# A change to a kernel

A Trainium2 kernel in raw Bass. Each change is traced through the code before it is run; then its result is given, and at the end why.

## The inputs

From the reference program:

~~~python
kernel_name = 'mk_flamingo_gated_d2_seqx_r8_d456e7'
~~~

The reference program's inputs, by name, type and shape:

~~~text
x: float32 [16, 64, 512]
ctx_4096: float32 [16, 64, 512]
g_xattn: float32 [2]
g_ffn: float32 [2]
L0_xattn_Wq: float32 [64, 64]
L0_xattn_bq: float32 [64]
L0_xattn_Wk: float32 [64, 64]
L0_xattn_bk: float32 [64]
L0_xattn_Wv: float32 [64, 64]
L0_xattn_bv: float32 [64]
L0_ffn_gate: float32 [8, 16]
L0_ffn_kernel: float32 [512, 512]
L0_ffn_bias: float32 [512]
L0_ffn_lora_A: float32 [16, 32, 512]
L0_ffn_lora_B: float32 [16, 512, 32]
L0_ffn_lora_A_shared: float32 [32, 512]
L0_ffn_lora_B_shared: float32 [512, 32]
L1_xattn_Wq: float32 [64, 64]
L1_xattn_bq: float32 [64]
L1_xattn_Wk: float32 [64, 64]
L1_xattn_bk: float32 [64]
L1_xattn_Wv: float32 [64, 64]
L1_xattn_bv: float32 [64]
L1_xattn_Wo: float32 [64, 64]
L1_xattn_bo: float32 [64]
L1_ffn_quantized_weights: int8 [512, 512]
L1_ffn_scale_values: float32 [4096, 1]
L1_ffn_bias: float32 [512]
~~~

## The kernel

This version passes the check below. Parts that the changes do not touch are left out, as marked.

~~~python
from contextlib import ExitStack
import concourse.bass as bass
from concourse import mybir
F32 = mybir.dt.float32
F32R = mybir.dt.float32r
I8 = mybir.dt.int8
I32 = mybir.dt.int32
ALU = mybir.AluOpType
ACT = mybir.ActivationFunctionType
AX = mybir.AxisListType
P = 128
C = 64
T = 512
NB = 16
PAIRS = NB * C // P
KC = T // P
H = 8
E = T // H
NL, R = 16, 32
QB_ = 64
EPS = 1e-5
Q1 = C + 1
def flamingo_two_layers(nc, a, out):
    with ExitStack() as ctx:
        def sb(name, shape, dt=F32):
            return ctx.enter_context(nc.sbuf_tensor(name, shape, dt))
        def ps(name, shape):
            return ctx.enter_context(nc.psum_tensor(name, shape, F32))
        def sem(name):
            return ctx.enter_context(nc.semaphore(name))
        scores = [ps("scores0", [P, 2, T]), ps("scores1", [P, 2, T])]
# ... lines 32 to 34 left out
        g6, g7 = gen[:, 0, :], gen[:, 1, :]
# ... lines 36 to 38 left out
        tg = sb("tg", [P, 4])
        GX0, GX1, GF0, GF1 = range(4)
# ... lines 41 to 47 left out
        diag_t = sb("diag_t", [P, 5, P])
        V0, WQ, WK, WV, WO = range(5)
        bv0_col = sb("bv0_col", [P, 1])
        bq1_row = sb("bq1_row", [P, 2, C])
        bk1_row = sb("bk1_row", [P, 2, C])
        bv1_col = sb("bv1_col", [P, 1])
        bo_col = sb("bo_col", [P, 1])
# ... lines 55 to 81 left out
        x_ln = sb("x_ln", [P, T])
        x_res = sb("x_res", [P, T])
# ... lines 84 to 93 left out
        x1 = sb("x1", [P, T])
# ... lines 95 to 99 left out
        ctx1 = sb("ctx1", [P, T])
# ... lines 101 to 103 left out
        x2 = sb("x2", [P, T])
        k1t = sb("k1t", [P, KC, P])
        q1t = sb("q1t", [P, KC, P])
        v1 = sb("v1", [P, T])
        head_max = sb("head_max", [P, H])
        shifted = sb("shifted", [P, H, E])
        prob1 = sb("prob1", [P, H, E])
        head_sum = sb("head_sum", [P, H])
        head_rec = sb("head_rec", [P, H])
        prob1t = sb("prob1t", [P, H, E])
        heads = sb("heads", [P, T])
        x3 = sb("x3", [P, T])
        x3b = sb("x3b", [P, T])
        yt_hi = sb("yt_hi", [P, KC, P], F32R)
        yt_lo = sb("yt_lo", [P, KC, P], F32R)
        x4 = sb("x4", [P, T])
        w_small = sem("w_small")
        w_ffn0 = sem("w_ffn0")
        w_lora = sem("w_lora")
# ... lines 123 to 152 left out
        x_ln_in = sem("x_ln_in")
        x_res_in = sem("x_res_in")
        ctx2_in = sem("ctx2_in")
        ctx1_in = sem("ctx1_in")
        stored = sem("stored")
# ... lines 158 to 161 left out
        ln_done = [sem(f"ln_done{i}") for i in range(4)]
        ca_done = sem("ca_done")
        cb_hi_done = sem("cb_hi_done")
        cb_lo_done = sem("cb_lo_done")
# ... lines 166 to 174 left out
        exp_done = sem("exp_done")
        v0_ready = sem("v0_ready")
# ... lines 177 to 181 left out
        x1_done = sem("x1_done")
        k1_ready = sem("k1_ready")
        k1_done = sem("k1_done")
        v1_ready = sem("v1_ready")
        v1_done = sem("v1_done")
        xt_ready = sem("xt_ready")
        xt_hi_done = sem("xt_hi_done")
# ... lines 189 to 199 left out
        p1_done = sem("p1_done")
        hsum_done = sem("hsum_done")
        hrec_done = sem("hrec_done")
        pt_ready = sem("pt_ready")
        pt_done = sem("pt_done")
        o1_ready = sem("o1_ready")
        heads_done = sem("heads_done")
        wo_ready = sem("wo_ready")
        x3_done = sem("x3_done")
        x3b_done = sem("x3b_done")
        yt_ready = sem("yt_ready")
        yt_hi_done = sem("yt_hi_done")
        yt_lo_done = sem("yt_lo_done")
        f1_ready = sem("f1_ready")
        x4_done = sem("x4_done")
        N_SMALL, N_LORA, N_FFN1 = 21, 6, 3
        x_rows = a["x"].rearrange("b c t -> (b c) t")
        c_rows = a["ctx_4096"].rearrange("b c t -> (b c) t")
        o_rows = out.rearrange("b c t -> (b c) t")
        def rows_of(dram, p):
            return dram[bass.ds(p * P, P), :]
        def whole(ap):
            return ap.rearrange("p a b -> p (a b)")
        block = ctx.enter_context(nc.Block())
        def passed(eng):
            eng.sem_inc(waits_passed, 1)
        def run(eng, before, step):
            before()
            step(0, True, False, False)
            step(1, True, True, False)
            with eng.Fori(2, PAIRS - 1) as t:
                step(t, True, True, True)
            step(PAIRS - 1, True, True, True, last=True)
            step(PAIRS, False, True, True)
            step(PAIRS + 1, False, False, True)
        @block.sync
        def _(sp):
            def load_ctx2(p):
                for k in range(2):
                    sp.dma_start(ctx2[C * k:C * k + C],
                                 rows_of(c_rows, p).rearrange("(b c) t -> c b t", b=2)).then_inc(ctx2_in, 16)
            def before():
                sp.sem_inc(stored, 16)
# ... lines 243 to 248 left out
                sp.dma_start(lora_b[:], a["L0_ffn_lora_B"].rearrange("n (a o) r -> (n a) o r", a=PAIRS)).then_inc(w_lora, 16)
                sp.dma_start(share_a[:], a["L0_ffn_lora_A_shared"]).then_inc(w_lora, 16)
                sp.dma_start(share_b[:], a["L0_ffn_lora_B_shared"].rearrange("(k p) r -> p k r", p=P)).then_inc(w_lora, 16)
                sp.dma_start(gate_t[:], a["L0_ffn_gate"].rearrange("b n -> n b"), allow_slow_non_contiguous=True).then_inc(w_lora, 16)
                sp.dma_start(low_b[C:Q1], a["L0_ffn_bias"].unsqueeze(0).unsqueeze(0).broadcast_to([1, PAIRS, T])).then_inc(w_lora, 16)
                sp.dma_start(q_words[:], a["L1_ffn_quantized_weights"].rearrange("(k p) i -> p k i", p=P)).then_inc(w_ffn1, 16)
                sp.dma_start(q_scale[:], a["L1_ffn_scale_values"].rearrange("(k p j) u -> p k (j u)", p=P, k=KC)).then_inc(w_ffn1, 16)
                sp.dma_start(b1_row[:], a["L1_ffn_bias"].partition_broadcast(P)).then_inc(w_ffn1, 16)
            def step(t, A, B, Cc, last=False):
                if A and B:
                    sp.wait_ge(x1_done, t)
                    sp.dma_start(x_res[:], rows_of(x_rows, t)).then_inc(x_res_in, 16)
                if A and not last:
                    sp.wait_ge(cb_lo_done, t + 1)
                    sp.wait_ge(ca_done, t + 1)
                    sp.wait_ge(cb_hi_done, t + 1)
                    load_ctx2(t + 1)
                if A:
                    if B:
                        sp.wait_ge(v1_ready, t)
                    sp.dma_start(ctx1[:], rows_of(c_rows, t)).then_inc(ctx1_in, 16)
                if A and not last:
                    sp.wait_ge(ln_done[0], t + 1)
                    sp.dma_start(x_ln[:], rows_of(x_rows, t + 1)).then_inc(x_ln_in, 16)
                if Cc:
                    sp.wait_ge(x4_done, t - 1)
                    sp.dma_start(rows_of(o_rows, t - 2), x4[:]).then_inc(stored, 16)
            run(sp, before, step)
            sp.wait_ge(stored, 16 * (PAIRS + 1))
        @block.scalar
        def _(act):
            def before():
                def load(dst, src):
                    act.dma_start(dst, src).then_inc(w_small, 16)
                for k in range(2):
                    load(wq_twice[:, k, :], a["L0_xattn_Wq"])
# ... lines 285 to 303 left out
            def prepare_ffn0():
                act.wait_ge(w_ffn0, 16 * KC)
                nc.scalar.activation(kern_hi[:], kern[:], ACT.Copy).then_inc(kern_hi_done, 1)
                for k in range(KC):
                    act.wait_ge(ae_ready, k + 1)
                    nc.scalar.activation(ae_hi[:, :, k, :], gen[:, k % 2, 0:PAIRS * R].rearrange("p (b r) -> p b r", b=PAIRS),
                                         ACT.Copy).then_inc(ae_hi_done, 1)
                act.wait_ge(sh_ready, 1)
                nc.scalar.activation(low_a_hi[:, :, R:2 * R], g6[:, 0:P].rearrange("p (k r) -> p k r", k=KC),
                                     ACT.Copy).then_inc(ae_hi_done, 1)
            def prepare_ffn1():
                for k in range(KC):
                    act.wait_ge(w1_ready, k + 1)
                    nc.scalar.activation(w1_hi[:, k, :], gen[:, k % 2, :], ACT.Copy).then_inc(w1_hi_done, 1)
            def split_ctx(p):
                act.wait_ge(ctx2_in, p * 32 + 32)
                if not (isinstance(p, int) and p == 0):
                    act.wait_ge(tr_ready, p * 4)
                nc.scalar.activation(cb[:], ctx2[:], ACT.Copy).then_inc(cb_hi_done, 1)
                nc.scalar.activation(ca[0:C], ctx2[0:C], ACT.Copy).then_inc(ca_done, 1)
            def exponentials(t, b, g):
                act.wait_ge(tr_ready, t * 4 + (2 * b + g + 1))
                nc.scalar.activation(prob[:, b, 2 * g:2 * g + 2, :], scores[g][:], ACT.Exp).then_inc(exp_done, 1)
            def step(t, A, B, Cc, last=False):
                if A:
                    for b in range(2):
                        act.wait_ge(qk_ready, t * 2 + (b + 1))
                        if isinstance(t, int) and t == 0:
                            act.wait_ge(m_done, 2)
                        nc.scalar.activation(qa[:, b, :], (bank_a, bank_b)[b][0:Q1, :], ACT.Identity,
                                             bias=qk_bias[:]).then_inc(qa_done, 1)
                    for b in range(2):
                        act.wait_ge(qa_done, t * 2 + (b + 1))
                        nc.scalar.activation(qb[C:P, b, :], qa[0:C, b, :].bitcast(F32), ACT.Copy).then_inc(qb_hi_done, 1)
                if isinstance(t, int) and t == 0:
                    act.wait_ge(w_small, 16 * (N_SMALL + 4))
                if B:
                    act.wait_ge(v1_ready, t)
                    nc.scalar.activation(v1[:], g7, ACT.Identity, bias=bv1_col[:]).then_inc(v1_done, 1)
                    act.wait_ge(xt_ready, t)
                    nc.scalar.activation(whole(xt_hi[:]), g6, ACT.Copy).then_inc(xt_hi_done, 1)
                    act.wait_ge(low_ready, t)
                    nc.scalar.activation(low[0:C, :], g7[0:C, 0:P], ACT.Copy).then_inc(low_done, 1)
                if Cc:
                    act.wait_ge(yt_ready, t - 1)
                    nc.scalar.activation(whole(yt_hi[:]), g7, ACT.Copy).then_inc(yt_hi_done, 1)
                if A:
                    for b in range(2):
                        for g in range(2):
                            if b == 0 and g == 1:
                                act.wait_ge(v0_ready, t + 1)
                                nc.scalar.activation(v0[:, :, :, 0:C], bank_a[:].rearrange("p (k b c) -> p k b c", k=KC, b=2),
                                                     ACT.Copy).then_inc(v0_done, 1)
                            exponentials(t, b, g)
                    if not last:
                        split_ctx(t + 1)
                if B:
                    act.wait_ge(shift_done, t)
                    nc.scalar.activation(prob1[:], shifted[:], ACT.Exp, scale=float(E) ** -0.5).then_inc(p1_done, 1)
                    act.wait_ge(pt_ready, t)
                    pt = gen[0:E].rearrange("e g (h d) -> e (g h) d", d=P)
                    for b in range(2):
                        nc.scalar.activation(prob1t[C * b:C * b + C], pt[:, :, C * b:C * b + C],
                                             ACT.Copy).then_inc(pt_done, 1)
                if isinstance(t, int) and t == 0:
                    prepare_ffn0()
                    prepare_ffn1()
            run(act, before, step)
        @block.tensor
        def _(pe):
# ... lines 374 to 423 left out
            def make_qk(t):
# ... lines 425 to 430 left out
                for b in range(2):
                    to = (bank_a, bank_b)[b][0:Q1, :]
                    mm(to, m_hi[:], cb[:, b, :], start=True, stop=False)
                    mm(to, m_lo[:], ca[0:C, b, :], start=False, stop=True).then_inc(qk_ready, 1)
            def natural(t, b, g):
                pe.wait_ge(qa_done, t * 2 + (b + 1))
                if b == 0 and g == 0 and isinstance(t, int) and t == 0:
                    pe.wait_ge(diag_done, 5)
                elif b == 0 and not (isinstance(t, int) and t == 0):
                    if g == 0:
                        pe.wait_ge(exp_done, t * 4 - 1)
                    else:
                        pe.wait_ge(x1_done, t)
                elif b == 1:
                    pe.wait_ge(max_done, t * 4 + (g + 1))
                for j in range(2):
                    c = 2 * g + j
                    last = mm(scores[g][:, j, :], qa[:, b, c * P:c * P + P], ca[:, b, :], start=True, stop=True)
                last.then_inc(nat_ready, 1)
# ... lines 450 to 458 left out
            def transposed(t, b, g):
                pe.wait_ge(row_done, t * 2 + (b + 1))
                pe.wait_ge(qb_lo_done, t * 2 + (b + 1))
                pe.wait_ge(qb_hi_done, t * 2 + (b + 1))
                if b == 0:
                    pe.wait_ge(max_done, t * 4 + (g + 3))
                else:
                    pe.wait_ge(exp_done, t * 4 + (g + 1))
                for j in range(2):
                    c = 2 * g + j
                    mm(scores[g][:, j, :], ca[:, b, c * P:c * P + P], qa[:, b, :], start=True, stop=False)
                    last = mm(scores[g][:, j, :], cb[:, b, c * P:c * P + P], qb[:, b, :], start=False, stop=True)
                last.then_inc(tr_ready, 1)
# ... lines 472 to 478 left out
            def values(t, b, s, chunks):
                pe.wait_ge(exp_done, t * 4 + (2 * b + s + 1))
                pe.wait_ge(v0_done, t + 1)
                pe.wait_ge(row_done, t * 2 + 2)
                for c in chunks:
                    at = ((c % 2) * 2 + b) * Q1
                    for k in (2 * s, 2 * s + 1):
                        last = mm((bank_a, bank_b)[c // 2][:, at:at + Q1], prob[:, b, k, c * P:c * P + P], v0[:, k, b, :],
                                  start=(b == 0 and k == 0 and c % 2 == 0),
                                  stop=(b == 1 and k == KC - 1 and c % 2 == 1))
                return last
            def turn_att(t):
                for c in range(KC):
                    if c % 2 == 0:
                        pe.wait_ge(att_done, t * 2 - (1 - c // 2))
                    if c == 0:
                        pe.wait_ge(exp_done, t * 4)
                    last = nc.tensor.transpose(scores[1][:, 0, c * P:c * P + P], att_t[:, c].rearrange("p b c -> p (b c)"),
                                               ident[:])
                last.then_inc(att_turned, 1)
            def make_k1(t):
                pe.wait_ge(ctx1_in, t * 16)
                if isinstance(t, int) and t == 1:
                    pe.wait_ge(w1_lo_done, KC)
                for c in range(KC):
                    last = mm(g7[:, c * P:c * P + P], ctx1[:, c * P:c * P + P], diag_t[:, WK, :], start=True, stop=True)
                last.then_inc(k1_ready, 1)
            def make_v1(t):
                pe.wait_ge(k1_done, t)
                mm(g7, diag_t[:, WV, :], ctx1[:], start=True, stop=True).then_inc(v1_ready, 1)
            def turn_x(t, Cc):
                pe.wait_ge(ln_done[1], t)
                if Cc:
                    pe.wait_ge(x3_done, t - 1)
                for c in range(KC):
                    last = nc.tensor.transpose(g6[:, c * P:c * P + P], norm[1][:, c * P:c * P + P], ident[:])
                last.then_inc(xt_ready, 1)
            def low_rank(t):
                pe.wait_ge(v1_done, t)
                pe.wait_ge(low_a_done, t * 2)
                pe.wait_ge(xt_lo_done, t)
                for c in range(KC):
                    for n, (w, x) in enumerate(((low_a_hi, xt_hi), (low_a_lo, xt_hi), (low_a_hi, xt_lo))):
                        last = mm(g7[0:Q1 + 1, 0:P], w[:, c, :], x[:, c, :], start=(c == 0 and n == 0),
                                  stop=(c == KC - 1 and n == 2))
                last.then_inc(low_ready, 1)
# ... lines 525 to 531 left out
            def make_q1(t):
                pe.wait_ge(ln_done[2], t)
                for c in range(KC):
                    last = mm(g6[:, c * P:c * P + P], norm[2][:, c * P:c * P + P], diag_t[:, WQ, :], start=True, stop=True)
                last.then_inc(q1_ready, 1)
            def head_scores(t, Cc):
                pe.wait_ge(q1_done, t)
                if Cc:
                    pe.wait_ge(x4_done, t - 1)
                else:
                    pe.wait_ge(low_done, t)
                passed(pe)
                for h in range(H):
                    rows = slice(E * (h % 2), E * (h % 2) + E)
                    for b in range(2):
                        cols = slice(C * b, C * b + C)
                        last = mm(gen[cols, h % 2, (h // 2) * E:(h // 2) * E + E], q1t[rows, h // 2, cols],
                                  k1t[rows, h // 2, cols], start=True, stop=True)
                last.then_inc(s1_ready, 1)
            def turn_probs(t):
                pe.wait_ge(p1_done, t)
                passed(pe)
                for n in range(H):
                    last = nc.tensor.transpose(gen[0:E, n // 4, (n % 4) * P:(n % 4) * P + P], prob1[:, n, :], ident[:])
                last.then_inc(pt_ready, 1)
# ... lines 557 to 566 left out
            def project(t):
                pe.wait_ge(heads_done, t - 1)
                mm(g6, diag_t[:, WO, :], heads[:], start=True, stop=True).then_inc(wo_ready, 1)
            def turn_y(t, B):
                pe.wait_ge(ln_done[3], t - 1)
                if B:
                    pe.wait_ge(low_done, t)
                for c in range(KC):
                    last = nc.tensor.transpose(g7[:, c * P:c * P + P], norm[3][:, c * P:c * P + P], ident[:])
                last.then_inc(yt_ready, 1)
            def ffn1(t):
                pe.wait_ge(yt_lo_done, t - 1)
                for c in range(KC):
                    for n, (x, w) in enumerate(((yt_hi, w1_hi), (yt_hi, w1_lo), (yt_lo, w1_hi))):
                        last = mm(g7, x[:, c, :], w[:, c, :], start=(c == 0 and n == 0), stop=(c == KC - 1 and n == 2))
                last.then_inc(f1_ready, 1)
            def step(t, A, B, Cc, last=False):
                if B:
                    make_k1(t)
                    turn_att(t)
                if A:
                    make_qk(t)
                if Cc:
                    project(t)
                if B:
                    make_v1(t)
                if A:
                    natural(t, 0, 0)
                    natural(t, 0, 1)
                if B:
                    turn_x(t, Cc)
                    low_rank(t)
                if A:
                    natural(t, 1, 0)
                    max_rows(t, 0)
                    natural(t, 1, 1)
                if Cc:
                    turn_y(t, B)
                if B:
                    ffn0(t)
                if A:
                    transposed(t, 0, 0)
                    max_rows(t, 1)
                    make_v0(t)
                    transposed(t, 0, 1)
                if Cc:
                    ffn1(t)
                if A:
                    transposed(t, 1, 0)
                if B:
                    make_q1(t)
                if A:
                    transposed(t, 1, 1)
                    values(t, 0, 0, range(KC))
                if B:
                    head_scores(t, Cc)
                if A:
                    values(t, 0, 1, range(KC))
                    values(t, 1, 0, range(KC))
                if B:
                    turn_probs(t)
                if A:
                    values(t, 1, 1, range(KC)).then_inc(num_ready, 1)
                if B:
                    head_values(t)
                if isinstance(t, int) and t == 0:
                    prepare_ffn0()
                    prepare_ffn1()
            run(pe, before, step)
        @block.vector
        def _(dve):
            v = nc.vector
            def ln_stats(i, src, count):
                v.bn_stats(stats[i][:], src[:]).then_inc(bn_done[i], 1)
                dve.wait_ge(bn_done[i], count)
                passed(dve)
                v.bn_aggr(mean_var[i][:], stats[i][:]).then_inc(mv_done[i], 1)
            def ln_apply(i, src, count):
                dve.wait_ge(rstd_done[i], count)
                v.tensor_scalar(norm[i][:], src[:], mean_var[i][:, 0:1], rstd[i][:], ALU.subtract,
                                ALU.mult).then_inc(ln_done[i], 1)
            def split_ctx_low(p):
                dve.wait_ge(cb_hi_done, p + 1)
                v.tensor_tensor(cb[C:P], ctx2[C:P], cb[C:P].bitcast(F32), ALU.subtract).then_inc(cb_lo_done, 1)
            def before():
# ... lines 652 to 664 left out
                for n in range(5):
                    src = scores[0][:, n // 4, (n % 4) * P:(n % 4) * P + P]
                    if n in (V0, WO):
                        v.tensor_scalar(diag_t[:, n, :], src, tg[:, (GX0 if n == V0 else GX1):][:, 0:1], None,
                                        ALU.mult).then_inc(diag_done, 1)
                    else:
                        v.tensor_copy(diag_t[:, n, :], src).then_inc(diag_done, 1)
                v.tensor_scalar(bv0_col[:], bv0_col[:], tg[:, GX0:GX0 + 1], None, ALU.mult).then_inc(row_bias_done, 1)
                split_ctx_low(0)
            def prepare_ffn0():
                dve.wait_ge(w_small, 16 * (N_SMALL + 4))
                v.tensor_scalar(bo_col[:], bo_col[:], tg[:, GX1:GX1 + 1], None, ALU.mult).then_inc(row_bias_done, 1)
                dve.wait_ge(pool_const, 2)
                v.tensor_reduce(eq_r[:], ident[:].rearrange("p (q r) -> p r q", q=4), AX.X, ALU.add).then_inc(gate_done, 1)
                v.tensor_reduce(eq_o[:], ident[:].rearrange("p (n o) -> p o n", n=NL), AX.X, ALU.add).then_inc(gate_done, 1)
                dve.wait_ge(gate_ready, 1)
                v.tensor_copy(gate_p[:], g6[:, 0:5 * PAIRS]).then_inc(gate_done, 1)
                dve.wait_ge(gate_done, 3)
                v.tensor_tensor(mix_a[:], gate_p[:, 0:KC * PAIRS].unsqueeze(2).broadcast_to([P, KC * PAIRS, R]),
# ... lines 684 to 715 left out
            def maximum(t, b, g):
                dve.wait_ge(nat_ready, t * 4 + (2 * b + g + 1))
                v.tensor_reduce(neg_max[:, b, 2 * g:2 * g + 2], scores[g][:], AX.X, ALU.max,
                                negate=True).then_inc(max_done, 1)
            def shift_row(t, b):
                dve.wait_ge(row_ready, t * 2 + (b + 1))
                v.tensor_tensor(qa[C:Q1, b, :], bank_b[0:1, :], qa[C:Q1, b, :].bitcast(F32), ALU.add).then_inc(row_done, 1)
            def step(t, A, B, Cc, last=False):
                if Cc:
                    dve.wait_ge(hrec_done, t - 1)
                    dve.wait_ge(o1_ready, t - 1)
                    v.tensor_tensor(heads[:].rearrange("p (h g e) -> p h g e", g=2, e=E),
                                    g6.rearrange("p (h g e) -> p h g e", g=2, e=E),
                                    head_rec[:].rearrange("p (g h) -> p h g", g=2).unsqueeze(3).broadcast_to([P, H // 2, 2, E]),
                                    ALU.mult).then_inc(heads_done, 1)
                if B:
                    dve.wait_ge(k1_ready, t)
                    v.tensor_tensor(k1t[:], g7.rearrange("p (k m) -> p k m", k=KC),
                                    whole(bk1_row[:]).unsqueeze(1).broadcast_to([P, KC, P]), ALU.add).then_inc(k1_done, 1)
                    dve.wait_ge(att_turned, t)
                    dve.wait_ge(x_res_in, t * 16)
                    if isinstance(t, int) and t == 1:
                        dve.wait_ge(row_bias_done, 1)
                    v.scalar_tensor_tensor(out=x1[:], in0=scores[1][:, 0, :], scalar=bv0_col[:], in1=x_res[:],
                                           op0=ALU.add, op1=ALU.add).then_inc(x1_done, 1)
                    dve.wait_ge(x1_done, t)
                    ln_stats(1, x1, t)
                if Cc:
                    dve.wait_ge(wo_ready, t - 1)
                    v.scalar_tensor_tensor(out=x3[:], in0=g6, scalar=bo_col[:], in1=x2[:], op0=ALU.add,
                                           op1=ALU.add).then_inc(x3_done, 1)
                    dve.wait_ge(x3_done, t - 1)
                    ln_stats(3, x3, t - 1)
                if B:
                    ln_apply(1, x1, t)
                if A:
                    for b in range(2):
                        dve.wait_ge(qa_done, t * 2 + (b + 1))
                        v.scalar_tensor_tensor(out=qb[0:C, b, :], in0=(bank_a, bank_b)[b][0:C, :], scalar=qk_bias[0:C, :],
                                               in1=qa[0:C, b, :].bitcast(F32), op0=ALU.add, op1=ALU.subtract).then_inc(qb_lo_done, 1)
                if Cc:
                    ln_apply(3, x3, t - 1)
                if A:
                    maximum(t, 0, 0)
                if B:
                    dve.wait_ge(xt_hi_done, t)
                    v.tensor_tensor(whole(xt_lo[:]), g6, whole(xt_hi[:]).bitcast(F32), ALU.subtract).then_inc(xt_lo_done, 1)
                if A:
                    maximum(t, 0, 1)
                    dve.wait_ge(x_ln_in, t * 16 + 16)
                    ln_stats(0, x_ln, t + 1)
                    maximum(t, 1, 0)
                    shift_row(t, 0)
                    maximum(t, 1, 1)
                if Cc:
                    dve.wait_ge(yt_hi_done, t - 1)
                    v.tensor_tensor(whole(yt_lo[:]), g7, whole(yt_hi[:]).bitcast(F32), ALU.subtract).then_inc(yt_lo_done, 1)
                if A:
                    ln_apply(0, x_ln, t + 1)
                    shift_row(t, 1)
                if B:
                    dve.wait_ge(f0_ready, t)
                    v.scalar_tensor_tensor(out=x2[:], in0=g6, scalar=tg[:, GF0:GF0 + 1], in1=x1[:], op0=ALU.mult,
                                           op1=ALU.add).then_inc(x2_done, 1)
                    dve.wait_ge(x2_done, t)
                    ln_stats(2, x2, t)
                if B:
                    ln_apply(2, x2, t)
                if Cc:
                    dve.wait_ge(f1_ready, t - 1)
                    dve.wait_ge(x3b_done, t - 1)
                    dve.wait_ge(stored, t * 16 - 16)
                    v.scalar_tensor_tensor(out=x4[:], in0=g7, scalar=tg[:, GF1:GF1 + 1], in1=x3b[:], op0=ALU.mult,
                                           op1=ALU.add).then_inc(x4_done, 1)
                if B:
                    dve.wait_ge(q1_ready, t)
                    v.tensor_tensor(q1t[:], g6.rearrange("p (k m) -> p k m", k=KC),
                                    whole(bq1_row[:]).unsqueeze(1).broadcast_to([P, KC, P]), ALU.add).then_inc(q1_done, 1)
                    dve.wait_ge(s1_ready, t)
                    s1 = gen[:, :, 0:H // 2 * E].rearrange("p g (h e) -> p g h e", e=E)
                    v.tensor_reduce(head_max[:].rearrange("p (g h) -> p g h", g=2), s1, AX.X, ALU.max).then_inc(hmax_done, 1)
                    dve.wait_ge(hmax_done, t)
                    v.tensor_tensor(shifted[:].rearrange("p (g h) e -> p g h e", g=2), s1,
                                    head_max[:].rearrange("p (g h) -> p g h", g=2).unsqueeze(3).broadcast_to([P, 2, H // 2, E]),
                                    ALU.subtract).then_inc(shift_done, 1)
                if A and not last:
                    split_ctx_low(t + 1)
                if B:
                    dve.wait_ge(p1_done, t)
                    v.tensor_reduce(head_sum[:], prob1[:], AX.X, ALU.add).then_inc(hsum_done, 1)
                    dve.wait_ge(hsum_done, t)
                    v.reciprocal(head_rec[:], head_sum[:]).then_inc(hrec_done, 1)
                if A:
                    dve.wait_ge(num_ready, t + 1)
                    prods = [bank[:, 0:4 * Q1].rearrange("p (k b c) -> p k b c", k=2, b=2) for bank in (bank_a, bank_b)]
                    for n in range(2):
# ... lines 812 to 822 left out
        def _(pool):
            g = nc.gpsimd
            def ln_rstd(i, count):
                pool.wait_ge(mv_done[i], count)
                passed(pool)
                g.tensor_scalar(var_eps[i][:], mean_var[i][:, 1:2], EPS, 1.0, ALU.add, ALU.mult).then_inc(eps_done[i], 1)
                pool.wait_ge(eps_done[i], count)
                g.tensor_tensor(rstd[i][:], var_eps[i][:], neg_half[:], ALU.pow).then_inc(rstd_done[i], 1)
# ... lines 831 to 841 left out
                                pattern=[[-4, KC], [-1, 4], [0, R]], channel_multiplier=1)
                g.affine_select(out=sel_b[:], in_=sel_b[:], compare_op=ALU.not_equal, fill=1.0, base=0,
                                pattern=[[-1, NL], [0, PAIRS]], channel_multiplier=1).then_inc(pool_const, 1)
            def step(t, A, B, Cc, last=False):
                if B:
                    ln_rstd(1, t)
                if Cc:
                    ln_rstd(3, t - 1)
                if B:
                    if isinstance(t, int) and t == 1:
                        pool.wait_ge(ae_lo_done, 5)
                        pool.wait_ge(ae_hi_done, 5)
                    else:
                        pool.wait_ge(low_ready, t - 1)
                    for full, part in ((ae_hi, low_a_hi), (ae_lo, low_a_lo)):
                        g.tensor_copy(part[:, :, 0:R],
                                      full[:].rearrange("p b k r -> p (b k r)")[:, bass.ds((t - 1) * KC * R, KC * R)]
                                      .rearrange("p (k r) -> p k r", k=KC).bitcast(F32)).then_inc(low_a_done, 1)
                if Cc:
                    pool.wait_ge(x3_done, t - 1)
                    if isinstance(t, int) is False or t == 2:
                        pool.wait_ge(b1_done, 1)
                    g.tensor_tensor(x3b[:], x3[:], b1_row[:], ALU.add).then_inc(x3b_done, 1)
                if A:
                    ln_rstd(0, t + 1)
                if B:
                    ln_rstd(2, t)
            run(pool, before, step)
_INS = ["x", "ctx_4096", "g_xattn", "g_ffn", "L0_xattn_Wq", "L0_xattn_bq", "L0_xattn_Wk", "L0_xattn_bk",
        "L0_xattn_Wv", "L0_xattn_bv", "L0_ffn_gate", "L0_ffn_kernel", "L0_ffn_bias", "L0_ffn_lora_A",
# ... lines 872 to 874 left out
def kernel(**inputs):
# ... lines 876 to 881 left out
    for name in _INS:
# ... lines 883 to 886 left out
        args[name] = nc.dram_tensor(f"in_{name}", arr.shape, _mybir.dt.from_np(arr.dtype), kind="ExternalInput").ap()
    out = nc.dram_tensor("out_x", (NB, C, T), _mybir.dt.float32, kind="ExternalOutput").ap()
# ... lines 889 to 892 left out
~~~

## The check

Each version is built for the chip and then run in the instruction-level simulator with its race detector on. The run must end, and the outputs must be finite and agree with the reference within bounds. A version can fail by a data race, a semaphore race, a deadlock, NaN or inf, wrong values, a read of memory that it has not written, or a refusal by the build. The simulator fills memory that was never written with NaN and refuses most reads of bytes that still belong to an earlier tile. The race detector takes semaphore waits and drains, with what follows from them, as order. Queue order serves between TensorE's matmuls and transposes, except in the row-tile case below; on another engine it does not order a compute instruction's write after an earlier compute instruction's read, whatever the distance. It also counts as data races, when nothing orders them, two engines on one PSUM bank and 32-partition quadrant, reads included; two matmuls from different row tiles of one tiling mode into one bank and quadrant; and two Pool instructions in which different Q7 cores both read or both write the same 16 partitions, the cores being counted from each operand's start partition. A wait on an engine's compute instruction covers its earlier compute instructions. Most reads of SBUF or PSUM bytes last written under another tensor's name are refused, padding included.

## Change 1, to the kernel above

~~~diff
--- before.py
+++ after.py
@@ -116,6 +116,7 @@
         x3b = sb("x3b", [P, T])
         yt_hi = sb("yt_hi", [P, KC, P], F32R)
         yt_lo = sb("yt_lo", [P, KC, P], F32R)
+        ffn1_gated = sb("ffn1_gated", [P, T])
         x4 = sb("x4", [P, T])
         w_small = sem("w_small")
         w_ffn0 = sem("w_ffn0")
@@ -182,6 +183,7 @@
         x1_done = sem("x1_done")
         k1_ready = sem("k1_ready")
         k1_done = sem("k1_done")
+        pn_done = sem("pn_done")
         v1_ready = sem("v1_ready")
         v1_done = sem("v1_done")
         xt_ready = sem("xt_ready")
@@ -211,6 +213,7 @@
         yt_hi_done = sem("yt_hi_done")
         yt_lo_done = sem("yt_lo_done")
         f1_ready = sem("f1_ready")
+        gated_done = sem("gated_done")
         x4_done = sem("x4_done")
         N_SMALL, N_LORA, N_FFN1 = 21, 6, 3
         x_rows = a["x"].rearrange("b c t -> (b c) t")
@@ -225,13 +228,15 @@
             eng.sem_inc(waits_passed, 1)
         def run(eng, before, step):
             before()
-            step(0, True, False, False)
-            step(1, True, True, False)
-            with eng.Fori(2, PAIRS - 1) as t:
-                step(t, True, True, True)
-            step(PAIRS - 1, True, True, True, last=True)
-            step(PAIRS, False, True, True)
-            step(PAIRS + 1, False, False, True)
+            step(0, True, False, False, False)
+            step(1, True, True, False, False)
+            step(2, True, True, True, False)
+            with eng.Fori(3, PAIRS - 1) as t:
+                step(t, True, True, True, True)
+            step(PAIRS - 1, True, True, True, True, last=True)
+            step(PAIRS, False, True, True, True)
+            step(PAIRS + 1, False, False, True, True)
+            step(PAIRS + 2, False, False, False, True)
         @block.sync
         def _(sp):
             def load_ctx2(p):
@@ -254,15 +259,7 @@
                 sp.dma_start(q_words[:], a["L1_ffn_quantized_weights"].rearrange("(k p) i -> p k i", p=P)).then_inc(w_ffn1, 16)
                 sp.dma_start(q_scale[:], a["L1_ffn_scale_values"].rearrange("(k p j) u -> p k (j u)", p=P, k=KC)).then_inc(w_ffn1, 16)
                 sp.dma_start(b1_row[:], a["L1_ffn_bias"].partition_broadcast(P)).then_inc(w_ffn1, 16)
-            def step(t, A, B, Cc, last=False):
-                if A and B:
-                    sp.wait_ge(x1_done, t)
-                    sp.dma_start(x_res[:], rows_of(x_rows, t)).then_inc(x_res_in, 16)
-                if A and not last:
-                    sp.wait_ge(cb_lo_done, t + 1)
-                    sp.wait_ge(ca_done, t + 1)
-                    sp.wait_ge(cb_hi_done, t + 1)
-                    load_ctx2(t + 1)
+            def step(t, A, B, Cc, D, last=False):
                 if A:
                     if B:
                         sp.wait_ge(v1_ready, t)
@@ -270,9 +267,17 @@
                 if A and not last:
                     sp.wait_ge(ln_done[0], t + 1)
                     sp.dma_start(x_ln[:], rows_of(x_rows, t + 1)).then_inc(x_ln_in, 16)
-                if Cc:
-                    sp.wait_ge(x4_done, t - 1)
-                    sp.dma_start(rows_of(o_rows, t - 2), x4[:]).then_inc(stored, 16)
+                if A and B:
+                    sp.wait_ge(x1_done, t)
+                    sp.dma_start(x_res[:], rows_of(x_rows, t)).then_inc(x_res_in, 16)
+                if D:
+                    sp.wait_ge(x4_done, t - 2)
+                    sp.dma_start(rows_of(o_rows, t - 3), x4[:]).then_inc(stored, 16)
+                if A and not last:
+                    sp.wait_ge(cb_lo_done, t + 1)
+                    sp.wait_ge(ca_done, t + 1)
+                    sp.wait_ge(cb_hi_done, t + 1)
+                    load_ctx2(t + 1)
             run(sp, before, step)
             sp.wait_ge(stored, 16 * (PAIRS + 1))
         @block.scalar
@@ -324,7 +329,7 @@
             def exponentials(t, b, g):
                 act.wait_ge(tr_ready, t * 4 + (2 * b + g + 1))
                 nc.scalar.activation(prob[:, b, 2 * g:2 * g + 2, :], scores[g][:], ACT.Exp).then_inc(exp_done, 1)
-            def step(t, A, B, Cc, last=False):
+            def step(t, A, B, Cc, D, last=False):
                 if A:
                     for b in range(2):
                         act.wait_ge(qk_ready, t * 2 + (b + 1))
@@ -335,11 +340,10 @@
                     for b in range(2):
                         act.wait_ge(qa_done, t * 2 + (b + 1))
                         nc.scalar.activation(qb[C:P, b, :], qa[0:C, b, :].bitcast(F32), ACT.Copy).then_inc(qb_hi_done, 1)
-                if isinstance(t, int) and t == 0:
-                    act.wait_ge(w_small, 16 * (N_SMALL + 4))
-                if B:
-                    act.wait_ge(v1_ready, t)
-                    nc.scalar.activation(v1[:], g7, ACT.Identity, bias=bv1_col[:]).then_inc(v1_done, 1)
+                if D:
+                    act.wait_ge(f1_ready, t - 2)
+                    nc.scalar.activation(ffn1_gated[:], g7, ACT.Copy, scale=tg[:, GF1:GF1 + 1]).then_inc(gated_done, 1)
+                if B:
                     act.wait_ge(xt_ready, t)
                     nc.scalar.activation(whole(xt_hi[:]), g6, ACT.Copy).then_inc(xt_hi_done, 1)
                     act.wait_ge(low_ready, t)
@@ -365,6 +369,13 @@
                     for b in range(2):
                         nc.scalar.activation(prob1t[C * b:C * b + C], pt[:, :, C * b:C * b + C],
                                              ACT.Copy).then_inc(pt_done, 1)
+                    act.wait_ge(o1_ready, t)
+                    nc.scalar.activation(heads[:], g6, ACT.Copy).then_inc(heads_done, 1)
+                if A:
+                    act.wait_ge(v1_ready, t + 1)
+                    if isinstance(t, int) and t == 0:
+                        act.wait_ge(w_small, 16 * (N_SMALL + 4))
+                    nc.scalar.activation(v1[:], scores[0][:, 1, :], ACT.Identity, bias=bv1_col[:]).then_inc(v1_done, 1)
                 if isinstance(t, int) and t == 0:
                     prepare_ffn0()
                     prepare_ffn1()
@@ -438,7 +449,8 @@
                     pe.wait_ge(diag_done, 5)
                 elif b == 0 and not (isinstance(t, int) and t == 0):
                     if g == 0:
-                        pe.wait_ge(exp_done, t * 4 - 1)
+                        pe.wait_ge(k1_done, t)
+                        pe.wait_ge(v1_done, t)
                     else:
                         pe.wait_ge(x1_done, t)
                 elif b == 1:
@@ -497,24 +509,25 @@
                                                ident[:])
                 last.then_inc(att_turned, 1)
             def make_k1(t):
-                pe.wait_ge(ctx1_in, t * 16)
+                pe.wait_ge(ctx1_in, t * 16 + 16)
+                pe.wait_ge(exp_done, t * 4 + 3)
+                for c in range(KC):
+                    last = mm(scores[0][:, 0, c * P:c * P + P], ctx1[:, c * P:c * P + P], diag_t[:, WK, :], start=True, stop=True)
+                last.then_inc(k1_ready, 1)
+            def make_v1(t):
+                mm(scores[0][:, 1, :], diag_t[:, WV, :], ctx1[:], start=True, stop=True).then_inc(v1_ready, 1)
+            def turn_x(t, Cc):
+                pe.wait_ge(ln_done[1], t)
                 if isinstance(t, int) and t == 1:
                     pe.wait_ge(w1_lo_done, KC)
-                for c in range(KC):
-                    last = mm(g7[:, c * P:c * P + P], ctx1[:, c * P:c * P + P], diag_t[:, WK, :], start=True, stop=True)
-                last.then_inc(k1_ready, 1)
-            def make_v1(t):
-                pe.wait_ge(k1_done, t)
-                mm(g7, diag_t[:, WV, :], ctx1[:], start=True, stop=True).then_inc(v1_ready, 1)
-            def turn_x(t, Cc):
-                pe.wait_ge(ln_done[1], t)
                 if Cc:
                     pe.wait_ge(x3_done, t - 1)
                 for c in range(KC):
                     last = nc.tensor.transpose(g6[:, c * P:c * P + P], norm[1][:, c * P:c * P + P], ident[:])
                 last.then_inc(xt_ready, 1)
-            def low_rank(t):
-                pe.wait_ge(v1_done, t)
+            def low_rank(t, D):
+                if D:
+                    pe.wait_ge(gated_done, t - 2)
                 pe.wait_ge(low_a_done, t * 2)
                 pe.wait_ge(xt_lo_done, t)
                 for c in range(KC):
@@ -537,7 +550,7 @@
             def head_scores(t, Cc):
                 pe.wait_ge(q1_done, t)
                 if Cc:
-                    pe.wait_ge(x4_done, t - 1)
+                    pe.wait_ge(yt_lo_done, t - 1)
                 else:
                     pe.wait_ge(low_done, t)
                 passed(pe)
@@ -549,7 +562,7 @@
                                   k1t[rows, h // 2, cols], start=True, stop=True)
                 last.then_inc(s1_ready, 1)
             def turn_probs(t):
-                pe.wait_ge(p1_done, t)
+                pe.wait_ge(pn_done, t)
                 passed(pe)
                 for n in range(H):
                     last = nc.tensor.transpose(gen[0:E, n // 4, (n % 4) * P:(n % 4) * P + P], prob1[:, n, :], ident[:])
@@ -575,33 +588,32 @@
                     last = nc.tensor.transpose(g7[:, c * P:c * P + P], norm[3][:, c * P:c * P + P], ident[:])
                 last.then_inc(yt_ready, 1)
             def ffn1(t):
-                pe.wait_ge(yt_lo_done, t - 1)
+                pe.wait_ge(yt_lo_done, t - 2)
                 for c in range(KC):
                     for n, (x, w) in enumerate(((yt_hi, w1_hi), (yt_hi, w1_lo), (yt_lo, w1_hi))):
                         last = mm(g7, x[:, c, :], w[:, c, :], start=(c == 0 and n == 0), stop=(c == KC - 1 and n == 2))
                 last.then_inc(f1_ready, 1)
-            def step(t, A, B, Cc, last=False):
-                if B:
-                    make_k1(t)
+            def step(t, A, B, Cc, D, last=False):
+                if B:
                     turn_att(t)
                 if A:
                     make_qk(t)
+                if D:
+                    ffn1(t)
+                if A:
+                    natural(t, 0, 0)
                 if Cc:
                     project(t)
                 if B:
-                    make_v1(t)
-                if A:
-                    natural(t, 0, 0)
+                    turn_x(t, Cc)
+                if A:
                     natural(t, 0, 1)
                 if B:
-                    turn_x(t, Cc)
-                    low_rank(t)
+                    low_rank(t, D)
                 if A:
                     natural(t, 1, 0)
                     max_rows(t, 0)
                     natural(t, 1, 1)
-                if Cc:
-                    turn_y(t, B)
                 if B:
                     ffn0(t)
                 if A:
@@ -610,22 +622,23 @@
                     make_v0(t)
                     transposed(t, 0, 1)
                 if Cc:
-                    ffn1(t)
+                    turn_y(t, B)
+                if B:
+                    make_q1(t)
                 if A:
                     transposed(t, 1, 0)
-                if B:
-                    make_q1(t)
-                if A:
+                    values(t, 0, 0, range(KC))
                     transposed(t, 1, 1)
-                    values(t, 0, 0, range(KC))
                 if B:
                     head_scores(t, Cc)
                 if A:
                     values(t, 0, 1, range(KC))
+                    make_k1(t)
                     values(t, 1, 0, range(KC))
                 if B:
                     turn_probs(t)
                 if A:
+                    make_v1(t)
                     values(t, 1, 1, range(KC)).then_inc(num_ready, 1)
                 if B:
                     head_values(t)
@@ -671,6 +684,9 @@
                         v.tensor_copy(diag_t[:, n, :], src).then_inc(diag_done, 1)
                 v.tensor_scalar(bv0_col[:], bv0_col[:], tg[:, GX0:GX0 + 1], None, ALU.mult).then_inc(row_bias_done, 1)
                 split_ctx_low(0)
+                dve.wait_ge(x_ln_in, 16)
+                ln_stats(0, x_ln, 1)
+                ln_apply(0, x_ln, 1)
             def prepare_ffn0():
                 dve.wait_ge(w_small, 16 * (N_SMALL + 4))
                 v.tensor_scalar(bo_col[:], bo_col[:], tg[:, GX1:GX1 + 1], None, ALU.mult).then_inc(row_bias_done, 1)
@@ -720,18 +736,8 @@
             def shift_row(t, b):
                 dve.wait_ge(row_ready, t * 2 + (b + 1))
                 v.tensor_tensor(qa[C:Q1, b, :], bank_b[0:1, :], qa[C:Q1, b, :].bitcast(F32), ALU.add).then_inc(row_done, 1)
-            def step(t, A, B, Cc, last=False):
-                if Cc:
-                    dve.wait_ge(hrec_done, t - 1)
-                    dve.wait_ge(o1_ready, t - 1)
-                    v.tensor_tensor(heads[:].rearrange("p (h g e) -> p h g e", g=2, e=E),
-                                    g6.rearrange("p (h g e) -> p h g e", g=2, e=E),
-                                    head_rec[:].rearrange("p (g h) -> p h g", g=2).unsqueeze(3).broadcast_to([P, H // 2, 2, E]),
-                                    ALU.mult).then_inc(heads_done, 1)
-                if B:
-                    dve.wait_ge(k1_ready, t)
-                    v.tensor_tensor(k1t[:], g7.rearrange("p (k m) -> p k m", k=KC),
-                                    whole(bk1_row[:]).unsqueeze(1).broadcast_to([P, KC, P]), ALU.add).then_inc(k1_done, 1)
+            def step(t, A, B, Cc, D, last=False):
+                if B:
                     dve.wait_ge(att_turned, t)
                     dve.wait_ge(x_res_in, t * 16)
                     if isinstance(t, int) and t == 1:
@@ -740,57 +746,55 @@
                                            op0=ALU.add, op1=ALU.add).then_inc(x1_done, 1)
                     dve.wait_ge(x1_done, t)
                     ln_stats(1, x1, t)
-                if Cc:
-                    dve.wait_ge(wo_ready, t - 1)
-                    v.scalar_tensor_tensor(out=x3[:], in0=g6, scalar=bo_col[:], in1=x2[:], op0=ALU.add,
-                                           op1=ALU.add).then_inc(x3_done, 1)
-                    dve.wait_ge(x3_done, t - 1)
-                    ln_stats(3, x3, t - 1)
-                if B:
-                    ln_apply(1, x1, t)
                 if A:
                     for b in range(2):
                         dve.wait_ge(qa_done, t * 2 + (b + 1))
                         v.scalar_tensor_tensor(out=qb[0:C, b, :], in0=(bank_a, bank_b)[b][0:C, :], scalar=qk_bias[0:C, :],
                                                in1=qa[0:C, b, :].bitcast(F32), op0=ALU.add, op1=ALU.subtract).then_inc(qb_lo_done, 1)
-                if Cc:
-                    ln_apply(3, x3, t - 1)
+                if B:
+                    ln_apply(1, x1, t)
                 if A:
                     maximum(t, 0, 0)
+                if Cc:
+                    dve.wait_ge(wo_ready, t - 1)
+                    if D:
+                        dve.wait_ge(x3b_done, t - 2)
+                    v.scalar_tensor_tensor(out=x3[:], in0=g6, scalar=bo_col[:], in1=x2[:], op0=ALU.add,
+                                           op1=ALU.add).then_inc(x3_done, 1)
                 if B:
                     dve.wait_ge(xt_hi_done, t)
                     v.tensor_tensor(whole(xt_lo[:]), g6, whole(xt_hi[:]).bitcast(F32), ALU.subtract).then_inc(xt_lo_done, 1)
                 if A:
                     maximum(t, 0, 1)
-                    dve.wait_ge(x_ln_in, t * 16 + 16)
-                    ln_stats(0, x_ln, t + 1)
                     maximum(t, 1, 0)
                     shift_row(t, 0)
                     maximum(t, 1, 1)
                 if Cc:
-                    dve.wait_ge(yt_hi_done, t - 1)
-                    v.tensor_tensor(whole(yt_lo[:]), g7, whole(yt_hi[:]).bitcast(F32), ALU.subtract).then_inc(yt_lo_done, 1)
-                if A:
-                    ln_apply(0, x_ln, t + 1)
-                    shift_row(t, 1)
+                    dve.wait_ge(x3_done, t - 1)
+                    ln_stats(3, x3, t - 1)
                 if B:
                     dve.wait_ge(f0_ready, t)
                     v.scalar_tensor_tensor(out=x2[:], in0=g6, scalar=tg[:, GF0:GF0 + 1], in1=x1[:], op0=ALU.mult,
                                            op1=ALU.add).then_inc(x2_done, 1)
                     dve.wait_ge(x2_done, t)
                     ln_stats(2, x2, t)
+                if Cc:
+                    ln_apply(3, x3, t - 1)
+                if A:
+                    shift_row(t, 1)
                 if B:
                     ln_apply(2, x2, t)
                 if Cc:
-                    dve.wait_ge(f1_ready, t - 1)
-                    dve.wait_ge(x3b_done, t - 1)
-                    dve.wait_ge(stored, t * 16 - 16)
-                    v.scalar_tensor_tensor(out=x4[:], in0=g7, scalar=tg[:, GF1:GF1 + 1], in1=x3b[:], op0=ALU.mult,
-                                           op1=ALU.add).then_inc(x4_done, 1)
+                    dve.wait_ge(yt_hi_done, t - 1)
+                    v.tensor_tensor(whole(yt_lo[:]), g7, whole(yt_hi[:]).bitcast(F32), ALU.subtract).then_inc(yt_lo_done, 1)
                 if B:
                     dve.wait_ge(q1_ready, t)
                     v.tensor_tensor(q1t[:], g6.rearrange("p (k m) -> p k m", k=KC),
                                     whole(bq1_row[:]).unsqueeze(1).broadcast_to([P, KC, P]), ALU.add).then_inc(q1_done, 1)
+                if A and not last:
+                    dve.wait_ge(x_ln_in, t * 16 + 32)
+                    ln_stats(0, x_ln, t + 2)
+                if B:
                     dve.wait_ge(s1_ready, t)
                     s1 = gen[:, :, 0:H // 2 * E].rearrange("p g (h e) -> p g h e", e=E)
                     v.tensor_reduce(head_max[:].rearrange("p (g h) -> p g h", g=2), s1, AX.X, ALU.max).then_inc(hmax_done, 1)
@@ -799,12 +803,21 @@
                                     head_max[:].rearrange("p (g h) -> p g h", g=2).unsqueeze(3).broadcast_to([P, 2, H // 2, E]),
                                     ALU.subtract).then_inc(shift_done, 1)
                 if A and not last:
+                    dve.wait_ge(v0_ready, t + 1)
+                    ln_apply(0, x_ln, t + 2)
                     split_ctx_low(t + 1)
                 if B:
                     dve.wait_ge(p1_done, t)
                     v.tensor_reduce(head_sum[:], prob1[:], AX.X, ALU.add).then_inc(hsum_done, 1)
                     dve.wait_ge(hsum_done, t)
                     v.reciprocal(head_rec[:], head_sum[:]).then_inc(hrec_done, 1)
+                    dve.wait_ge(hrec_done, t)
+                    v.tensor_tensor(prob1[:], prob1[:], head_rec[:].unsqueeze(2).broadcast_to([P, H, E]),
+                                    ALU.mult).then_inc(pn_done, 1)
+                if A:
+                    dve.wait_ge(k1_ready, t + 1)
+                    v.tensor_tensor(k1t[:], scores[0][:, 0, :].rearrange("p (k m) -> p k m", k=KC),
+                                    whole(bk1_row[:]).unsqueeze(1).broadcast_to([P, KC, P]), ALU.add).then_inc(k1_done, 1)
                 if A:
                     dve.wait_ge(num_ready, t + 1)
                     prods = [bank[:, 0:4 * Q1].rearrange("p (k b c) -> p k b c", k=2, b=2) for bank in (bank_a, bank_b)]
@@ -842,11 +855,10 @@
                                 pattern=[[-4, KC], [-1, 4], [0, R]], channel_multiplier=1)
                 g.affine_select(out=sel_b[:], in_=sel_b[:], compare_op=ALU.not_equal, fill=1.0, base=0,
                                 pattern=[[-1, NL], [0, PAIRS]], channel_multiplier=1).then_inc(pool_const, 1)
-            def step(t, A, B, Cc, last=False):
+                ln_rstd(0, 1)
+            def step(t, A, B, Cc, D, last=False):
                 if B:
                     ln_rstd(1, t)
-                if Cc:
-                    ln_rstd(3, t - 1)
                 if B:
                     if isinstance(t, int) and t == 1:
                         pool.wait_ge(ae_lo_done, 5)
@@ -857,15 +869,20 @@
                         g.tensor_copy(part[:, :, 0:R],
                                       full[:].rearrange("p b k r -> p (b k r)")[:, bass.ds((t - 1) * KC * R, KC * R)]
                                       .rearrange("p (k r) -> p k r", k=KC).bitcast(F32)).then_inc(low_a_done, 1)
-                if Cc:
-                    pool.wait_ge(x3_done, t - 1)
-                    if isinstance(t, int) is False or t == 2:
+                if D:
+                    pool.wait_ge(gated_done, t - 2)
+                    pool.wait_ge(stored, t * 16 - 32)
+                    g.tensor_tensor(x4[:], ffn1_gated[:], x3b[:], ALU.add).then_inc(x4_done, 1)
+                if Cc:
+                    ln_rstd(3, t - 1)
+                if B:
+                    ln_rstd(2, t)
+                if Cc:
+                    if isinstance(t, int) and t == 2:
                         pool.wait_ge(b1_done, 1)
                     g.tensor_tensor(x3b[:], x3[:], b1_row[:], ALU.add).then_inc(x3b_done, 1)
-                if A:
-                    ln_rstd(0, t + 1)
-                if B:
-                    ln_rstd(2, t)
+                if A and not last:
+                    ln_rstd(0, t + 2)
             run(pool, before, step)
 _INS = ["x", "ctx_4096", "g_xattn", "g_ffn", "L0_xattn_Wq", "L0_xattn_bq", "L0_xattn_Wk", "L0_xattn_bk",
         "L0_xattn_Wv", "L0_xattn_bv", "L0_ffn_gate", "L0_ffn_kernel", "L0_ffn_bias", "L0_ffn_lora_A",
~~~

### Trace

1. Hunks in order.
   - `ffn1_gated` is a new [P, 512] fp32 SBUF tensor. `pn_done` and `gated_done` are new semaphores.
   - `run` gains a fourth stage D; the loop covers t = 3..6 (PAIRS = 16*64/128 = 8), with a tail to step 10.
   - SP: x_res and ctx2 loads move later, and the store moves to D (rows t-3).
   - Act: takes over the gate multiply, `heads` and an earlier `v1`; the `w_small` wait moves.
   - PE: k1 and v1 move from g7 to the two banks of `scores[0]`, one step earlier. `ffn1` moves to the next step. `turn_y`, `make_q1`, `values` and `turn_x` are reordered.
   - DVE: normalises `prob1` in place, moves k1t to stage A, runs LayerNorm 0 one pair ahead, and drops the x4 and heads work.
   - Pool: computes x4 and reorders its rstd work.

2. Stage counts. D runs at t = 3..10, eight stores, rows 0..7. `stored` starts at 16 and ends at 16 + 128 = 144 = `16 * (PAIRS + 1)`. Before x4 at step t, t-3 stores exist, so 16 + 16(t-3) = `t * 16 - 32`: 16 at t=3, 128 at t=10. `x4_done` reaches t-2 at step t. These agree.

3. k1 and v1 banks. Each half of `scores[0]` is 512 fp32, one 2 KiB bank. `make_k1(t)` waits `exp_done >= 4t+3`, the exp of b=1, g=0, the last reader of `scores[0]`. `make_v1` follows on PE. DVE reads bank 0 and Act reads bank 1, so they do not meet. The next writer, `natural(t,0,0)`, waits `k1_done` t and `v1_done` t, which are the totals after step t-1.

4. ctx1. SP at step 0 loads pair 0, giving 16; `make_k1(0)` waits 16. At step t, `sp.wait_ge(v1_ready, t)` covers both readers of the old pair. `diag_t` is covered by `diag_done` 5 in `natural(0,0,0)`.

5. k1t and v1 reuse. DVE overwrites k1t after `s1_ready` t, so `head_scores(t)` has read it. Act overwrites v1 after `o1_ready` t. At t=8 there is no `natural`; `q1_done` covers the earlier k1t write, and `low_done`, a later Act instruction, covers v1.

6. Is `bk1_row` loaded when k1t first reads it? That read moves from step 1 to step 0. The printed DVE wait `w_small, 16 * (N_SMALL + 4)` sits in DVE's own `prepare_ffn0`, which DVE calls at the end of step 0. Act's own wait now follows the exponentials, so `k1_ready` 1 does not carry it. The order therefore rests on which loads fall within the first 21 and on what DVE waits for in `before`; both are left out (285–303 and 652–664). This remains open and is not counted as a finding.

7. g7 in order: `ffn1(t)`, Act's gated read, `low_rank`, `turn_y`, `head_scores`, `turn_probs`. `low_rank` waits `gated_done` t-2, `turn_y` waits `low_done` t, and `head_scores` waits `yt_lo_done` t-1. x4 no longer reads g7.
   Step 9 has Cc and D but no B, so `turn_y` there waits only `ln_done[3]` 8. Could it overwrite g7 under the gated read? Pool waits `gated_done` 7 before x4, then issues `ln_rstd(3, 8)`; `rstd_done[3]` leads to `ln_done[3]`. The read is ordered.

8. x3 and x3b on Pool. x4 reads x3b, and the same step later writes x3b, a write after a read on one engine. Between them, `pool.wait_ge(eps_done[3], t-1)` waits on a Pool instruction issued after x4, which covers it. The new x3b reads x3 after `mv_done[3]`. DVE waits `x3b_done` t-2 before rewriting x3. `b1_done` is still waited on at step 2, now unrolled.

9. `ffn1_gated` reuse. Act's write at step t follows `f1_ready` t-2, from PE's wait on `yt_lo_done` t-2. That descends from `rstd_done[3]` of step t-1, issued after the x4 that read the buffer. Step 10 follows the Cc of step 9 in the same way. The scale is a [P,1] pointer; the Trainium skill (ScalarE: Activation LUTs) allows scale as such an operand. `Copy` with it gives g7 times GF1, the old product.

10. `yt_hi` and `yt_lo` are rewritten at step t after `ffn1(t)` reads them: Act has waited `f1_ready`, and DVE follows through `yt_hi_done`. At t=2 no `ffn1` exists yet.

11. Softmax. DVE scales `prob1` after `hrec_done`, which covers the reduction's read. `turn_probs` waits `pn_done`. Head index n is the same (g h) order in `prob1` and `head_rec`, so plain-copied heads equal the old scaled ones. Act rewrites `prob1` only after an earlier `pt_ready`. `heads` is written after `o1_ready` t, behind `project(t)`; the next `project` waits `heads_done` t.

12. LayerNorm 0. `before` consumes x_ln 16 as count 1. Step 0: SP waits `ln_done[0]` 1 and loads pair 1, and DVE waits 32 and makes count 2. Step 6 makes count 8; step 7 makes none. Pool has matching `ln_rstd(0, 1)` and `ln_rstd(0, t+2)`. `norm[0]` is rewritten after `v0_ready` t+1; its reader `make_v0` is left out. `mean_var[0]` is rewritten after a `bn_done` wait that covers the older DVE reads.

13. Gen after preparation. The `w1_lo_done` wait moves to `turn_x(1)`, the first printed g6/g7 write of step 1. x2 is rewritten after `x3_done` t-1 is waited on, so its x3 read is over.

14. Cycles at t=3. PE runs `turn_att`, `make_qk`, `ffn1`, `natural(0,0)`, `project`, `turn_x`. Act reaches `f1_ready` after qa and qb, and DVE takes maximum(0,0) before `wo_ready`; both match. Act's `yt_ready` wait precedes exp(0,0), while `turn_y` follows `transposed(0,1)`, which needs only `max_done`, row and qb. `ln_done[3]` needs `f0_ready`, issued earlier by `ffn0`. `transposed(1,0)` needs `row_done`, and DVE's `shift_row(t,1)` precedes `ln_apply(2)`.
    SP's ctx2 load waits `x4_done` 1, which needs only the gated read and earlier Pool work. DVE runs shift before `split_ctx_low`, and Act runs `split_ctx` before `prob1`. k1t waits on `make_k1`, which PE issues before `turn_probs`. The final v1 at step 7 follows `make_v1(7)`. No cycle appears.

15. Weighing. The printed counts, bank reuse and values hold. The riskiest printed access is the step-9 write of g7 by `turn_y`, closed by `pool.wait_ge(gated_done, t - 2)` ahead of `ln_rstd(3, t - 1)`. The unclosed doubt is the first `bk1_row` read of step 6, which would be a data race if its load were among the last four. The forecast is a pass, with that reservation.

Verdict before the run: it passes the check (chance of passing: 62 in 100).

### Result

The version failed with a data race.

~~~text
RaceCondition: Single-core race (core 0)
READ(x3b) without proper synchronization with prior op WRITE(x3b) which is Pool instruction #105, but this READ is only synchronized with Pool instructions through #104.
Prior Instruction I-2478 :  PL TensorTensor out=[dt.float32@x3b_set:[[512, 128], [1, 512]]] in=[dt.float32@x3_set:[[512, 128], [1, 512]], dt.float32@b1_row_set:[[512, 128], [1, 512]]] op=AluOpType.add  update:S[x3b_done]++1
Current Instruction I-2481 :  PL TensorTensor wait:S[stored]>=112 out=[dt.float32@x4_set:[[512, 128], [1, 512]]] in=[dt.float32@ffn1_gated_set:[[512, 128], [1, 512]], dt.float32@x3b_set:[[512, 128], [1, 512]]] op=AluOpType.add  update:S[x4_done]++1
~~~

## Trying a fix

The message says that I-2481, the Pool add into `x4`, reads `x3b` without being ordered after Pool instruction #105, I-2478, the add that writes `x3b`; the read is covered only through #104. Its wait `stored` >= 112 is `t * 16 - 32` at t = 9. Step 8 has no A, so its last Pool instruction is the `x3b` write. Step 9 has no B, so `ln_rstd(1, t)` is skipped and x4 follows after `gated_done` and `stored` alone. In steps 3 to 8 the `eps_done[1]` wait inside `ln_rstd(1, t)` covers the write. The change's D block on Pool set this off; the old DVE x4 waited on `x3b_done`. The repair supplies that wait at x4. Step 10 has the same gap after step 9, so one wait in the D block mends both.

~~~diff
--- before.py
+++ after.py
@@ -872,4 +872,5 @@
                 if D:
                     pool.wait_ge(gated_done, t - 2)
+                    pool.wait_ge(x3b_done, t - 2)
                     pool.wait_ge(stored, t * 16 - 32)
                     g.tensor_tensor(x4[:], ffn1_gated[:], x3b[:], ALU.add).then_inc(x4_done, 1)
~~~

`x3b_done` gains one at each Cc step from t = 2, so it stands at t - 2 when step t begins: 1 at t = 3, 7 at t = 9 and 8 at t = 10. The wait therefore names exactly the write that x4 reads and cannot deadlock. The next increment is issued later on Pool, after the wait. No memory or semaphore is added. The remaining risk is a second fault in steps 9 or 10 that the stop hid; the printed waits there appear complete. Chance of passing: 90 in 100.

The patched version passed the check.

The run confirms that the added `x3b_done` wait in the D block clears the check; the patched version was not run on a chip. It cures the fault for steps 9 and 10 alike, though no run tested step 10's wait alone. In steps 3 to 8, where `ln_rstd(1, t)` already covers the write, the wait adds no order. Nothing of the change is given up.

## Why change 1 failed

By the check's text, order comes from semaphore waits and drains; queue order serves only TensorE, so a Pool read of an earlier Pool write needs a covering wait. Before the change DVE computed x4 after `dve.wait_ge(x3b_done, t - 1)`.

Chip: unclear. Both operands start at partition 0, so each core reads what it wrote. The Trainium skill (GPSIMD Engine Reference) warns of a Pool read of partitions that a different core wrote in the preceding Pool instruction; here the core is the same.

The trace in hindsight. Step 8 went wrong. It quotes the pair as "x4 reads x3b, and the same step later writes x3b, a write after a read on one engine" and closes that direction correctly, through `eps_done[3]`. The other direction, x4 reading the previous step's x3b write, was never tested; the data was taken to be there.

Walking Pool's `step` through the tail would have shown it. Step 7 had already noted that step 9 lacks B, but used this only for g7. The removed DVE wait on `x3b_done`, printed in the diff, belonged to the moved x4, and no step followed it.

Step 15's "The riskiest printed access is the step-9 write of g7 by `turn_y`" therefore falls, and the forecast of a pass with it. Its sentence on counts, bank reuse and values stands, since the repair only adds a wait. The `bk1_row` doubt of step 6 is no fault to the checker: the patched version keeps those lines and passes.

To carry over. When an operation moves to the queue of the engine that produces its operand, and that engine is not TensorE, check the read after write as well as the write after read, in every step and above all in those where the optional instructions whose waits covered it are absent.
